# A change to a kernel

A Trainium2 kernel in raw Bass. Each change is traced through the code before it is run; then its result is given, and at the end why.

## The inputs

From the reference program:

~~~python
kernel_name = 'mk_prb_d1_jaxref_r8_5d4ddb'
_drawn_inputs = setup_inputs
def setup_inputs(seed: int=0):
    np.random.seed(seed)
    _w = jnp.asarray
    def _L0_attn_setup():
        import jax, jax.numpy as jnp
        import numpy as np
        B, S, D = (2, 256, 128)
        H, DH = (16, 64)
        SCALE = DH ** (-0.5)
        key = jax.random.key(seed)
        ks = jax.random.split(key, 5)
        def w(k, shape):
            return jax.random.normal(k, shape, dtype=jnp.float32) * 0.02
        return {'x': jax.random.normal(ks[0], (B, S, D), dtype=jnp.float32), 'Wq': w(ks[1], (D, H * DH)), 'Wk': w(ks[2], (D, H * DH)), 'Wv': w(ks[3], (D, H * DH)), 'Wo': w(ks[4], (H * DH, D)), 'bo': jnp.zeros((D,), dtype=jnp.float32)}
    _L0_attn_in = _L0_attn_setup()
    def _L0_ffn_setup():
        import jax, jax.numpy as jnp
        import numpy as np
        B, T, D, E = (4, 128, 128, 8)
        HD = 4 * D
        key = jax.random.key(seed)
        k1, k2, k3, k4 = jax.random.split(key, 4)
        std = 0.5 * D ** (-0.5)
        bound = 3.0 ** 0.5 * std
        x = jax.random.normal(k1, (B, T, D), dtype=jnp.float32)
        router_w = jax.random.normal(k2, (E, D), dtype=jnp.float32) * 0.02
        expert_fc = jax.random.uniform(k3, (E, D, HD), dtype=jnp.float32, minval=-bound, maxval=bound)
        expert_proj = jax.random.normal(k4, (E, D, HD), dtype=jnp.float32) * 0.02
        return {'x': x, 'router_w': router_w, 'expert_fc': expert_fc, 'expert_proj': expert_proj}
    _L0_ffn_in = _L0_ffn_setup()
    _d = {'L0_attn_x': _L0_attn_in['x'], 'L0_attn_Wq': _L0_attn_in['Wq'], 'L0_attn_Wk': _L0_attn_in['Wk'], 'L0_attn_Wv': _L0_attn_in['Wv'], 'L0_attn_Wo': _L0_attn_in['Wo'], 'L0_attn_bo': _L0_attn_in['bo'], 'L0_ffn_router_w': _L0_ffn_in['router_w'], 'L0_ffn_expert_fc': _L0_ffn_in['expert_fc'], 'L0_ffn_expert_proj': _L0_ffn_in['expert_proj']}
    _x0 = _d['L0_attn_x']
    _d['L0_attn_x'] = jax.random.normal(jax.random.fold_in(jax.random.key(seed), 1), (1, 2048, 128), dtype=_x0.dtype)
    del _x0
    return _d
def setup_inputs(seed=0):
    import zlib
    import numpy as np
    out = dict(_drawn_inputs(seed))
    spreads = {'L0_attn_bo': (0.0, 0.316)}
    factors = {'L0_attn_Wq': 8.0, 'L0_attn_Wk': 8.0, 'L0_attn_Wv': 8.0, 'L0_attn_Wo': 8.0}
    for name, (base, spread) in spreads.items():
        noise = np.random.default_rng([zlib.crc32(name.encode()), seed]).standard_normal(out[name].shape)
        drawn = base * np.exp(spread * noise) if base else spread * noise
        out[name] = jnp.asarray(drawn.astype(out[name].dtype))
    for name, factor in factors.items():
        out[name] = (out[name] * factor).astype(out[name].dtype)
    return out
~~~

## The kernel

This version passes the check below. Parts that the changes do not touch are left out, as marked.

~~~python
from contextlib import ExitStack
import numpy as np
import concourse.bass as bass
from concourse import mybir
F32 = mybir.dt.float32
F32R = mybir.dt.float32r
U32 = mybir.dt.uint32
I32 = mybir.dt.int32
ALU = mybir.AluOpType
ACT = mybir.ActivationFunctionType
AX = mybir.AxisListType
S, D, H, DH = 2048, 128, 16, 64
E, HD = 8, 512
P = 128
NT = S // P
QB = 512
JB = S // QB
TB = QB // P
PAIRS = H // 2
NB = PAIRS * JB
NC = HD // P
SCALE = DH ** -0.5
EPS = 1e-5
class Lin:
    def __init__(self, off, coef=0, i=None):
        self.off, self.coef, self.i = off, (coef if i is not None else 0), i
    def __add__(self, k):
        return Lin(self.off + k, self.coef, self.i)
    def __sub__(self, k):
        return self + (-k)
    def __floordiv__(self, k):
        assert self.coef % k == 0
        return Lin(self.off // k, self.coef // k, self.i)
    def __mod__(self, k):
        assert self.coef % k == 0
        return self.off % k
    def place(self, a, r=0):
        v = a * self.off + r
        return v if self.i is None else self.i * (a * self.coef) + v
    def times(self, a, r=0):
        assert self.i is None or a * self.off + r >= 1
        return self.place(a, r)
def wait(eng, sem, value):
    if isinstance(value, int) and value <= 0:
        return
    eng.wait_ge(sem, value)
def address(eng, value):
# ... lines 48 to 63 stand in the diff
def layer(nc, x, wq, wk, wv, wo, bo, router_wT, fc, projT, out):
    with ExitStack() as ctx:
        def sb(name, shape, dt=F32):
            return ctx.enter_context(nc.sbuf_tensor(name, shape, dt))
        def sem(name):
            return ctx.enter_context(nc.semaphore(name))
        def bank(name, n=1):
            return ctx.enter_context(nc.psum_tensor(name, [P, n * QB], F32))
        Y = sb("Y", [P, NT, D])
        xT, xhi, xlo = sb("xT", [P, S]), sb("xhi", [P, S], F32R), sb("xlo", [P, S], F32R)
        ident, ones = sb("ident", [P, P]), sb("ones", [P, P])
        own = [slice(0, DH), slice(DH, P)]
# ... lines 76 to 84 stand in the diff
        wo_s = [sb(f"wo{k}", [P, D]) for k in range(2)]
        EX = [[sb(f"ex{h}{k}", [P, QB]) for k in range(SLOTS)] for h in range(2)]
        acc = [[sb(f"acc{h}{k}", [P, QB]) for k in range(2)] for h in range(2)]
        xn = V[1]
        back = xT[:, :].rearrange("p (t d) -> p t d", d=D)
        halves, mean_var = sb("halves", [P, NT, 6]), sb("mean_var", [P, NT, 2])
        std, rstd = sb("std", [P, NT]), sb("rstd", [P, NT])
        bob, eps = sb("bob", [P, D]), sb("eps", [P, 1])
        rw = sb("rw", [P, E])
        top, slot = sb("top", [P, NT]), sb("slot", [P, NT], U32)
        tiles_of, end, first_tile = (sb(n_, [P, E]) for n_ in ("tiles_of", "end", "first_tile"))
        owner, owner_i = sb("owner", [P, TILES]), sb("owner_i", [P, TILES], I32)
# ... lines 97 to 109 left out
        on = osb
        mx, nm = sb("mx", [P, 2, UNITS]), sb("nm", [P, 2, 2 * TB])
        mrow = sb("mrow", [2 * TB, P], F32R)
        MB_all, SB_all = bank("MB", 3), bank("SB", 3)
        MB, SB = ([a[:, k * QB:(k + 1) * QB] for k in range(3)] for a in (MB_all, SB_all))
        OB, XB = bank("OB"), bank("XB")
        t_s, t_m, t_pv, t_q, t_k, t_v, t_den, t_wo, t_nm = (
            sem(f"t_{n}") for n in ("s", "m", "pv", "q", "k", "v", "den", "wo", "nm"))
        a_e, a_o, a_q, a_k, a_w, a_v, a_nm, a_den = (
            [sem("a_e0"), sem("a_e1")], *(sem(f"a_{n}") for n in ("o", "q", "k", "w", "v", "nm", "den")))
        v_m, v_nm, v_q, v_k, v_w, v_rd, v_y = (
            sem(f"v_{n}") for n in ("m", "nm", "q", "k", "w", "rd", "y"))
        sums = [[sem(f"sum{h}_{k}") for k in range(2)] for h in range(2)]
        g_on, g_k0, a_k0, d_one = sem("g_on"), sem("g_k0"), sem("a_k0"), sem("d_one")
        d_x, d_c = [sem(f"d_x{j}") for j in range(JB)], sem("d_c")
        v_half, v_mv, a_std, v_rs, v_xn, t_x, a_x, g_lo, g_y, g_i, g_z = (sem(n_) for n_ in (
            "v_half", "v_mv", "a_std", "v_rs", "v_xn", "t_x", "a_x", "g_lo", "g_y", "g_i", "g_z"))
        a_q0 = sem("a_q0")
        t_lg, t_rk, v_r, v_mask, v_slot, v_own, d_sort = (
            sem(n_) for n_ in ("t_lg", "t_rk", "v_r", "v_mask", "v_slot", "v_own", "d_sort"))
# ... lines 130 to 136 stand in the diff
        v_y0 = sem("v_y0")
        d_out = sem("d_out")
        QD, KD = 6 * 16, 6 * 16
        def unit(n, kt, h):
            g = UNITS + 2 * kt + h + LEAD
            return n + g // UNITS, g % UNITS
        def units(n, kt, h):
            g = 2 * kt + h
            if n.off == 0 and g < 2 * (LEAD - MIDDLE):
                return [(n + 1, MIDDLE + 2 * g), (n + 1, MIDDLE + 2 * g + 1)] if g < LEAD - MIDDLE else \
# ... lines 147 to 175 stand in the diff
            for n in range(1, NB):
                block(Lin(n))
            last()
# ... lines 179 to 195 stand in the diff
            return a.unsqueeze(2).to_broadcast([P, a.shape[1], n])
        def under(a, n):
            return a.unsqueeze(1).to_broadcast([P, n, a.shape[1]])
        def has_tile(n):
            return TILE0 <= n.off < TILE0 + TILES
        with nc.Block() as block:
            @block.sync
            def _(sp):
# ... lines 204 to 208 left out
                def load_wo(pair):
                    rows = bass.ds(address(sp, pair.place(P)), P)
                    if pair.i is not None or pair.off:
                        wait(sp, t_wo, pair.times(JB, 1 - JB))
                    sp.dma_start(wo_s[pair % 2][:, :], wo[rows, :]).then_inc(d_wo[pair % 2], 16)
# ... lines 214 to 232 stand in the diff
                    for h in range(2):
                        copy(K1[0][h][other[h], q], K1[0][h][own[h], q], d_k0[c])
# ... lines 235 to 245 stand in the diff
                    e = sp.value_load(owner_i[0:1, bass.ds(r.place(1), 1)], min_val=0, max_val=E - 1)
                    sp.dma_start(tok[:, :], sorted_x[bass.ds(r.place(P), P), :]).then_inc(d_tile, 16)
                    sp.dma_start(w1[:, :], fc[bass.ds(e, 1), :, :].rearrange("e d h -> d (e h)")).then_inc(d_tile, 16)
                    sp.dma_start(w2[:, :, :], projT[bass.ds(e, 1), :, :].rearrange("e (c p) d -> p (e c) d", p=P))\
                      .then_inc(d_tile, 16)
                def store_tile(r):
                    wait(sp, a_res, r.times(1, 1))
                    sp.dma_start(sorted_y[bass.ds(r.place(P), P), :], res[:, :]).then_inc(d_res, 16)
                def first():
# ... lines 255 to 257 left out
                    load_w(Lin(0))
# ... lines 259 to 263 left out
                    load_w(Lin(1))
                    load_wo(Lin(0))
                    sp.wait_ge(d_q0, 32)
                    sp.wait_ge(a_q0, 1)
                    sp.sem_inc(d_q[0], QD)
                    for c in range(JB):
                        sp.wait_ge(d_k0[c], 32)
                    sp.wait_ge(g_k0, 2 * JB)
# ... lines 272 to 278 stand in the diff
                    sp.dma_start(sorted_x.rearrange("(r p) d -> p r d", p=P), under(res[:, :], TILES)).then_inc(d_res, 16)
                    place_max(Lin(0))
                def one(n):
                    pair = n // JB
                    if n % JB == 1:
                        if before(n, NB - 2 * JB):
                            load_w(pair + 2)
# ... lines 286 to 295 stand in the diff
                    if spread[1]:
# ... lines 297 to 308 stand in the diff
                        sp.wait_ge(v_y, NB - JB + j + 1)
                        sp.wait_ge(v_back, j + 1)
                        sp.dma_start(chunk(ov, j), chunk(Y, j)).then_inc(d_out, 16)
                    for q in range(TB):
                        k = NT - TB + q
                        sp.wait_ge(v_y, NB + q)
# ... lines 315 to 318 left out
            def _(pool):
                def add(n, kt, h):
                    a, done = acc[h][n % 2], sums[h][n % 2]
                    wait(pool, a_e[h], n.times(NT, kt + 1))
                    if kt == 1:
                        src = EX[h][0]
                    else:
                        wait(pool, done, added(n, kt - 1))
                        src = a
                    pool.tensor_tensor(a[:, :], src[:, :], EX[h][ex_slot(kt)][:, :], ALU.add).then_inc(done, 1)
# ... lines 329 to 337 left out
                def low_x(j):
                    q = slice(j * QB, (j + 1) * QB)
                    pool.wait_ge(a_x, j + 1)
                    pool.tensor_tensor(xlo[:, q], xT[:, q], xhi[:, q], ALU.subtract).then_inc(g_lo, 1)
                def low_k0(c):
                    q = slice(c * QB, (c + 1) * QB)
                    pool.wait_ge(a_k, c + 1)
                    for h in range(2):
                        pool.tensor_tensor(K2[0][h][own[h], q], EX[0][c][own[h], :], K1[0][h][own[h], q], ALU.subtract)                            .then_inc(g_k0, 1)
# ... lines 347 to 351 left out
                def fetch_results(ks):
                    pool.wait_ge(d_res, 16 * (TILES + 1))
                    pool.wait_ge(t_v, NB)
                    for k in ks:
                        pool.indirect_dma_start(back[:, k, :], None, sorted_y, indexed(k)).then_inc(d_back, 16)
                def first():
# ... lines 358 to 370 left out
                    for a, n, step, base in ((falling, E, -1, E), (tokens_in, NT, P, 0), (tile_no, TILES, 1, 0)):
                        ins = pool.iota(a[:, :], [[step, n]], base=base, channel_multiplier=0,
                                        allow_small_or_imprecise_dtypes=True)
                    ins.then_inc(g_i, 1)
                    pool.wait_ge(g_i, 6)
                    k_zeros, q_zeros = ([t[h][other[h], :] for t in ts for h in range(2)] for ts in (K2, Q2))
                    def zero(z):
                        pool.memset(z.bitcast(F32), 0.0).then_inc(g_z, 1)
                    for z in k_zeros[:2] + q_zeros[:2]:
                        zero(z)
                    pool.wait_ge(g_z, 4)
# ... lines 382 to 385 left out
                    pool.wait_ge(g_z, 6)
# ... lines 387 to 391 left out
                    for c in range(JB):
                        low_k0(c)
# ... lines 394 to 400 stand in the diff
                        pool.tensor_tensor(chunk(Y, j), chunk(Y, j), under(bob[:, :], TB), ALU.add).then_inc(g_y, 1)
                def one(n):
                    for kt in range(1, NT):
                        if kt == AT_ON and not (n.i is None and n.off == 0):
                            normalise(n - 1)
                        if kt == AT_UP + 1 and has_tile(n):
                            square(n - TILE0)
                        if on_pool(n, kt):
                            add(n, kt, 0)
                        add(n, kt, 1)
                        if (n.off, kt) in SORT:
                            sort_tokens((SORT.index((n.off, kt)),))
                        if (n.off, kt) in FETCH:
                            fetch_results((FETCH.index((n.off, kt)),))
                schedule(pool, first, one, lambda: None)
            @block.scalar
            def _(act):
                def exps(n, kt):
                    for h in range(2):
                        wait(act, t_s, n.times(2 * NT, 2 * kt + h + 1))
                        old = slot_before(n, kt)
# ... lines 422 to 428 stand in the diff
                    wait(act, t_q, pair.times(JB, -JB))
                    act.activation(whi[k][:, :, :], wraw[k][:, 0:2, :], ACT.Copy).then_inc(a_w, 1)
                def high_q(m):
                    wait(act, t_q, m.times(1, 1))
# ... lines 433 to 448 stand in the diff
                            wait(act, d_sort, 16 * NT)
                        wait(act, t_pv, pair.times(NT * JB, 1 - NT * JB))
                        act.activation(V[pair % 2][:, c * TB:(c + 1) * TB, :].rearrange("p t d -> p (t d)"), XB[:, :],
                                       ACT.Copy).then_inc(a_v, 1)
                def max_rows(m):
# ... lines 454 to 460 stand in the diff
                    wait(act, t_pv, n.times(NT, NT))
                    act.activation(osb[:, :], OB[:, :], ACT.Copy).then_inc(a_o, 1)
                def take_sums(n):
                    wait(act, t_den, n.times(1, 1))
                    act.activation(rd[:, :], XB[:, :], ACT.Copy).then_inc(a_den, 1)
                def root(j):
                    c = slice(j * TB, (j + 1) * TB)
# ... lines 468 to 470 left out
                def turned(j):
                    q = slice(j * QB, (j + 1) * QB)
                    act.wait_ge(t_x, j + 1)
                    act.activation(xhi[:, q], TX[j][:, :], ACT.Copy)
                    act.activation(xT[:, q], TX[j][:, :], ACT.Copy).then_inc(a_x, 1)
                def high_k0(c):
                    act.wait_ge(t_k, c + 1)
                    for h in range(2):
                        ins = act.activation(K1[0][h][own[h], c * QB:(c + 1) * QB], START[c][own[h], :], ACT.Copy)
                    ins.then_inc(a_k0, 1)
                    act.activation(EX[0][c][:, :], START[c][:, :], ACT.Copy).then_inc(a_k, 1)
                def high_q0():
                    act.wait_ge(t_q, 1)
                    for h in range(2):
                        ins = act.activation(Q1[0][h][own[h], :], START_Q[own[h], :], ACT.Copy, scale=SCALE)
                    ins.then_inc(a_q, 1)
                def copy_q0():
                    act.wait_ge(a_q, 1)
                    for h in range(2):
                        ins = act.activation(Q2[0][h][own[h], :], Q1[0][h][own[h], :], ACT.Copy)
                    ins.then_inc(a_q0, 1)
                def copy_tokens(r):
                    wait(act, t_tok, r.times(1, 1))
                    act.activation(tokT[:, :], XB[:, 0:P], ACT.Copy).then_inc(a_tok, 1)
                def rectify(r):
                    wait(act, t_up, r.times(1, 1))
                    act.activation(up[:, :], XB[:, :], ACT.Relu).then_inc(a_up, 1)
                def take_result(r):
                    wait(act, t_down, r.times(1, 1))
                    wait(act, d_res, r.times(16, 16))
                    act.activation(res[:, :], XB[:, 0:D], ACT.Copy).then_inc(a_res, 1)
                def first():
# ... lines 503 to 518 left out
                    for u in range(UNITS // 2):
                        if u == 5:
                            high_k0(3)
                        if u in BETWEEN:
                            kind, c = BETWEEN[u]
# ... lines 524 to 528 left out
                def one(n):
                    for kt in range(NT):
# ... lines 531 to 540 left out
                        if kt == 0 and n % JB == 0 and before(n, NB - JB):
                            split_w(n // JB + 1)
                        if kt == 0 and not (n.i is None and n.off == 0):
# ... lines 544 to 546 left out
                        if kt == AT_DEN and not (n.i is None and n.off == 0):
                            take_sums(n - 1)
                        if kt == AT_T and before(n, NB - 1):
                            max_rows(n + 1)
                schedule(act, first, one, lambda: take_o(Lin(NB - 1)))
            @block.vector
            def _(dve):
# ... lines 554 to 560 stand in the diff
                    dve.tensor_reduce(mx[:, 0, u:u + JB + 1:JB], PAIR[p % 2].rearrange("p (a k) -> p a k", a=2), AX.X,
                                      ALU.max).then_inc(v_m, 2)
                def minus_max(m):
                    wait(dve, v_m, m.times(UNITS, UNITS))
                    wait(dve, t_nm, m.times(1, -1))
                    dve.tensor_reduce(nm[:, m % 2, :], mx[:, m % 2, :].rearrange("p (a b) -> p a b", b=JB), AX.X,
                                      ALU.max, negate=True).then_inc(v_nm, 1)
                def add(n, kt):
                    a = acc[0][n % 2]
                    wait(dve, a_e[0], n.times(NT, kt + 1))
                    if kt == 1:
                        src = EX[0][0]
                    else:
                        wait(dve, sums[0][n % 2], added(n, kt - 1))
# ... lines 575 to 587 stand in the diff
                    dve.tensor_tensor(wlo[k][:, :, :], wraw[k][:, 0:2, :], whi[k][:, :, :], ALU.subtract).then_inc(v_w, 1)
                def statistics(j):
                    tiles = range(j * TB, (j + 1) * TB)
                    dve.wait_ge(d_x[j], 16)
                    for k in tiles:
                        ins = dve.bn_stats(halves[:, k, :], Y[:, k, :])
                    ins.then_inc(v_half, 1)
                    dve.wait_ge(v_half, j + 1)
                    for k in tiles:
                        ins = dve.bn_aggr(mean_var[:, k, :], halves[:, k, :])
                    ins.then_inc(v_mv, 1)
                def rows(j):
                    c = slice(j * TB, (j + 1) * TB)
# ... lines 601 to 603 left out
                    for k in range(j * TB, (j + 1) * TB):
                        ins = dve.tensor_scalar(xn[:, k, :], Y[:, k, :], mean_var[:, k, 0:1], rstd[:, k:k + 1],
                                                ALU.subtract, ALU.mult)
                    ins.then_inc(v_xn, 1)
# ... lines 608 to 614 stand in the diff
                def step(ins):
                    routed[0] += 1
                    ins.then_inc(v_r, 1)
                    dve.wait_ge(v_r, routed[0])
                def choose():
                    logit = XB[:, 0:NT * E].rearrange("p (t e) -> p e t", e=E)
# ... lines 621 to 623 left out
                    step(dve.tensor_reduce(top[:, :], by_tile, AX.X, ALU.max))
                    step(dve.tensor_tensor(pick[:, :, :], logit, under(top[:, :], E), ALU.is_equal))
                    step(dve.tensor_tensor(pick[:, :, :], pick[:, :, :], over(falling[:, :], NT), ALU.mult))
                    step(dve.tensor_reduce(top[:, :], pick[:, :, :].rearrange("p e t -> p t e"), AX.X, ALU.max))
                    dve.tensor_tensor(mask[:, :, :], pick[:, :, :], under(top[:, :], E), ALU.is_equal).then_inc(v_mask, 1)
                def rank(part):
                    if part == 0:
                        count_tokens()
                    elif part == 1:
                        first_tiles()
                    else:
                        find_slots()
# ... lines 636 to 646 left out
                def first_tiles():
# ... lines 648 to 652 left out
                    step(dve.scalar_tensor_tensor(out=place[:, :, :], in0=over(first_tile[:, :], NT), scalar=float(P),
                                                  in1=place[:, :, :], op0=ALU.mult, op1=ALU.add))
                def find_slots():
                    step(dve.tensor_tensor(place[:, :, :], place[:, :, :], mask[:, :, :], ALU.mult))
                    step(dve.tensor_reduce(top[:, :], place[:, :, :].rearrange("p e t -> p t e"), AX.X, ALU.add))
                    dve.tensor_copy(slot[:, :], top[:, :]).then_inc(v_slot, 1)
                def find_owners():
                    step(dve.tensor_tensor(past[:, :, :], over(tile_no[:, :], E), under(end[:, :], TILES), ALU.is_ge))
                    step(dve.tensor_reduce(owner[:, :], past[:, :, :], AX.X, ALU.add))
                    dve.tensor_scalar(owner_i[:, :], owner[:, :], float(E - 1), None, ALU.min).then_inc(v_own, 1)
                def take_back(j):
                    dve.wait_ge(d_back, 16 * NT)
                    dve.wait_ge(v_y, NB - 2)
# ... lines 666 to 676 stand in the diff
                    dve.reciprocal(rd[:, cols], rd[:, cols]).then_inc(v_rd, 1)
                def sum_up(n):
                    wait(dve, t_wo, n.times(1, 1))
                    if n.off == NB - 2:
                        dve.wait_ge(v_back, JB)
                    y = Y[:, (n % JB) * TB:(n % JB + 1) * TB, :].rearrange("p t d -> p (t d)")
                    dve.tensor_tensor(y, XB[:, :], y, ALU.add).then_inc(v_y, 1)
                def first():
# ... lines 685 to 687 left out
                    low_w(Lin(0))
# ... lines 689 to 694 left out
                    for p in range(UNITS // 2):
                        maxima_pair(p)
                        if p in BETWEEN:
                            kind, c = BETWEEN[p]
# ... lines 699 to 706 left out
                def one(n):
                    start = n.i is None and n.off == 0
                    for kt in range(NT):
# ... lines 710 to 712 left out
                        if kt == AT_NM and before(n, NB - 1):
                            minus_max(n + 1)
                        if kt in AT_KV and before(n, NB - JB):
                            kind, pair, c = kv_jobs(n)[AT_KV.index(kt)]
                            if kind == "k":
                                low_k(pair, c)
                        for m in q_jobs(n, kt):
# ... lines 720 to 736 stand in the diff
                            take_back(BACK.index(kt))
                        if kt == AT_WO:
                            if start:
                                dve.wait_ge(g_y, JB)
                            else:
                                sum_up(n - 1)
                def last():
                    def sum_head(q, h):
                        y = Y[:, NT - TB + q, :]
                        if h == 0:
                            dve.wait_ge(v_back, JB)
                            dve.wait_ge(t_wo, NB + q // 2)
                        else:
                            dve.wait_ge(v_y0, q + 1)
                        dve.scalar_tensor_tensor(out=y, in0=LAST[q // 2][h][:, q * P:(q + 1) * P], scalar=rd[:, 2 * q + h:2 * q + h + 1],
                                                 in1=y, op0=ALU.mult, op1=ALU.add).then_inc((v_y0, v_y)[h], 1)
                    dve.wait_ge(t_den, NB)
                    dve.reciprocal(rd[:, 0:2 * TB], XB[:, 0:2 * TB]).then_inc(v_rd, 1)
                    dve.wait_ge(v_rd, 2 * (NB - 1) + 1)
# ... lines 756 to 762 left out
            def _(pe):
# ... lines 764 to 781 left out
                def ranks():
# ... lines 783 to 787 left out
                    pe.matmul(XB[:, NT * E:2 * NT * E], ones[:, :], chosen, start=True, stop=True).then_inc(t_rk, 1)
                def turn_tokens(r):
                    take_spare(a_tok, r.times(1, 1))
                    wait(pe, d_tile, r.times(48, 48))
                    pe.transpose(XB[:, 0:P], tok[:, :], ident[:, :]).then_inc(t_tok, 1)
                def expert_up(r):
                    take_spare(a_up, r.times(1, 1))
                    wait(pe, a_tok, r.times(1, 1))
                    for c in range(NC):
                        mm = pe.matmul(XB[:, c * P:(c + 1) * P], w1[:, c * P:(c + 1) * P], tokT[:, :], start=True, stop=True)
                    mm.then_inc(t_up, 1)
                def expert_down(r):
                    take_spare(a_res, r.times(1, 1))
                    wait(pe, g_hid, r.times(1, 1))
                    for c in range(NC):
# ... lines 803 to 829 stand in the diff
                    for a in range(2):
                        u = ORDER[2 * p + a]
                        h, q, c = u // (TB * JB), u // JB % TB, u % JB
                        mm = pe.matmul(PAIR[p % 2][:, a * QB:(a + 1) * QB], Q1[0][h][:, q * P:(q + 1) * P],
                                       K1[0][h][:, c * QB:(c + 1) * QB], start=True, stop=True)
                    mm.then_inc(t_m, 2)
                def times_v(n, kt, tiles):
                    for h in range(2):
                        wait(pe, a_e[h], n.times(NT, kt + tiles))
                    if kt == 0:
                        wait(pe, a_o, n.times(1))
                        wait(pe, a_v, (n // JB).times(JB, JB))
                    for k in range(kt, kt + tiles):
                        for h in (0, 1) if (k - kt) % 2 == 0 else (1, 0):
                            mm = pe.matmul(OB[own[h], :], V[(n // JB) % 2][:, k, own[h]], EX[h][ex_slot(k)][:, :],
                                           start=(k == 0), stop=(k == NT - 1))
                    mm.then_inc(t_pv, tiles)
# ... lines 847 to 886 left out
                def turn_max(m):
                    if m.off == 0:
                        pe.wait_ge(a_k, JB)
# ... lines 890 to 894 left out
                    pe.transpose(bank[0:2 * TB, 0:P], nm[:, m % 2, :], ident[:, :]).then_inc(t_nm, 1)
                def first():
                    pe.wait_ge(g_i, 4)
                    def first_k(c):
# ... lines 899 to 901 left out
                        if c == 3:
                            pe.wait_ge(a_k, 1)
# ... lines 904 to 914 left out
                    pe.wait_ge(d_q0, 32)
                    for p in range(UNITS // 2):
# ... lines 917 to 921 left out
                        if p in BETWEEN:
                            kind, c = BETWEEN[p]
# ... lines 924 to 934 left out
                def one(n):
                    start = n.i is None and n.off == 0
                    for kt in range(NT):
# ... lines 938 to 943 left out
                        if has_tile(n):
                            if kt == AT_TOK:
                                turn_tokens(n - TILE0)
                            if kt == AT_UP:
                                expert_up(n - TILE0)
                            if kt == AT_DOWN:
                                expert_down(n - TILE0)
                        if kt in AT_KV and before(n, NB - JB):
                            make_kv(*kv_jobs(n)[AT_KV.index(kt)])
                        for m in q_jobs(n, kt):
                            make_q(m)
                        if kt == AT_WO and not start:
                            project(n - 1)
                        if kt == AT_T and before(n, NB - 1):
# ... lines 958 to 970 stand in the diff
                    take_spare(v_rd, 2 * (NB - 1) + 1)
                    for h in range(2):
                        wait(pe, sums[h][n % 2], added(n, NT - 1))
                    for q in range(TB):
                        for h in range(2):
                            mm = pe.matmul(XB[:, 2 * q + h:2 * q + h + 1], acc[h][n % 2][:, q * P:(q + 1) * P], ones[:, 0:1],
                                           start=True, stop=True)
                    mm.then_inc(t_den, 1)
                    pe.wait_ge(a_o, NB)
                    pe.wait_ge(v_m, UNITS * NB)
# ... lines 981 to 987 left out
def kernel(L0_attn_x, L0_attn_Wq, L0_attn_Wk, L0_attn_Wv, L0_attn_Wo, L0_attn_bo, L0_ffn_router_w, L0_ffn_expert_fc,
# ... lines 989 to 992 left out
    ins = {
# ... lines 994 to 997 left out
    ins = {n: np.ascontiguousarray(a) for n, a in ins.items()}
# ... lines 999 to 1003 left out
~~~

## The check

Each version is built for the chip and then run in the instruction-level simulator with its race detector on. The run must end, and the outputs must be finite and agree with the reference within bounds. A version can fail by a data race, a semaphore race, a deadlock, NaN or inf, wrong values, a read of memory that it has not written, or a refusal by the build. The simulator fills memory that was never written with NaN and refuses most reads of bytes that still belong to an earlier tile.

## Change 1, to the kernel above

~~~diff
--- before.py
+++ after.py
@@ -48,16 +48,17 @@
     return value if isinstance(value, int) else eng.snap(value)
 LEAD = 8
 UNITS = 2 * TB * JB
-SLOTS = 6
-BATCH = 4
-AT_DEN, AT_KV, AT_Q, AT_WO, AT_NM, AT_T = 4, (1, 9), 7, 11, 11, 12
-AT_INV, AT_ON = (4, 8), 9
-AT_TOK, AT_UP, AT_DOWN = 2, 3, 6
+SLOTS = 9
+BATCH = 8
+QS = 3
+AT_DEN, AT_KV, AT_Q, AT_WO, AT_NM, AT_T = 8, (1, 9), 5, 13, 11, 12
+AT_INV, AT_ON = 8, 10
+AT_TOK, AT_UP, AT_DOWN = 2, 3, 10
 TILES = NT + E - 1
 TILE0 = 3
-AT_Q2, AT_RANK = 2, 3
-AT_PLACE, AT_OWN = (4, 8, 12), (1, 12)
-SORT = [(0, kt) for kt in range(13, NT)] + [(1, kt) for kt in range(1, 14)]
+AT_RANK = 7
+AT_PLACE, AT_OWN = 8, (1, 0)
+SORT = [(0, kt) for kt in range(10, NT)] + [(1, kt) for kt in range(1, 11)]
 FETCH = [(n, kt) for n in (NB - 4, NB - 3) for kt in (2, 4, 6, 8, 11, 14)] + [(NB - 2, kt) for kt in range(1, 8, 2)]
 BACK = (12, 13, 14, 15)
 assert FETCH[0][0] >= TILE0 + TILES and len(SORT) == len(FETCH) == NT
@@ -76,9 +77,9 @@
         other = [slice(DH, P), slice(0, DH)]
         maxrow = [slice(DH, DH + 1), slice(0, 1)]
         K1, K2 = ([[sb(f"{n}_{k}{h}", [P, S], F32R) for h in range(2)] for k in range(2)] for n in ("K1", "K2"))
-        Q1, Q2 = ([[sb(f"{n}_{k}{h}", [P, QB], F32R) for h in range(2)] for k in range(JB)] for n in ("Q1", "Q2"))
+        Q1, Q2 = ([[sb(f"{n}_{k}{h}", [P, QB], F32R) for h in range(2)] for k in range(QS)] for n in ("Q1", "Q2"))
         V = [sb(f"V{k}", [P, NT, P]) for k in range(2)]
-        qhi, qlo, khi, klo = (sb(n, [P, QB], F32R) for n in ("qhi", "qlo", "khi", "klo"))
+        high, low = (sb(n, [P, QB], F32R) for n in ("high", "low"))
         wraw = [sb(f"wraw{k}", [P, 3, P]) for k in range(2)]
         whi = [sb(f"whi{k}", [P, 2, P], F32R) for k in range(2)]
         wlo = [sb(f"wlo{k}", [P, 2, P], F32R) for k in range(2)]
@@ -130,7 +131,7 @@
         d_tile, t_tok, t_up, t_down, a_tok, a_up, a_res, g_hid, d_res, d_back, v_back = (
             sem(n_) for n_ in ("d_tile", "t_tok", "t_up", "t_down", "a_tok", "a_up", "a_res", "g_hid", "d_res",
                                "d_back", "v_back"))
-        d_q, d_nm = ([sem(f"d_{n}{k}") for k in range(JB)] for n in ("q", "nm"))
+        d_q, d_nm = ([sem(f"d_{n}{k}") for k in range(QS)] for n in ("q", "nm"))
         d_k, d_w, d_wo = ([sem(f"d_{n}{k}") for k in range(2)] for n in ("k", "w", "wo"))
         d_k0 = [sem(f"d_k0{c}") for c in range(JB)]
         d_q0 = sem("d_q0_")
@@ -147,29 +148,48 @@
                     [(n + 1, LEAD + g)]
             m, u = unit(n, kt, h)
             return [(m, u)] if before(m, NB) else []
-        def in_ring(i):
-            return i if i < 2 else (i + 1) % 3
+        def bank_of(n, i):
+            return (UNITS * n.off + i) % 3
         def ring_before(n, i):
-            return (n - 1, {0: 29, 1: 30, 4: 31}[i]) if i in (0, 1, 4) else (n, i - (2 if i < 4 else 3))
+            return (n, i - 3) if i >= 3 else (n - 1, i - 3 + UNITS)
+        def on_dve(n):
+            k = n.off
+            if k == NB - 1:
+                return {t: [t] for t in range(1, NT)}
+            if k == NB - 2:
+                return {8: [5, 6], 12: [9, 10, 11, 12], 13: [13], 14: [14], NT: [15]}
+            if k == 0:
+                return {NT: [12, 13, 14, 15]}
+            if k == 1:
+                return {8: [4, 5, 6], NT: [12, 13, 14, 15]}
+            return {8: [5, 6], NT: [12, 13, 14, 15] if k >= FETCH[0][0] else [13, 14, 15]}
         def on_pool(n, kt):
-            if n.off == NB - 1 or (n.off == NB - 2 and kt >= 9):
-                return False
-            return kt % BATCH == 1 or (kt % BATCH == 2 and n.off != 1)
+            return all(kt not in tiles for tiles in on_dve(n).values())
         def ex_slot(kt):
-            return SLOTS - 1 if kt == NT - 1 else kt % (SLOTS - 1)
+            return SLOTS - 1 if kt == BATCH else kt % BATCH
         def slot_before(n, kt):
-            if kt == NT - 1:
+            if kt % BATCH == 0:
                 return n - 1, kt
-            return (n, kt - SLOTS + 1) if kt >= SLOTS - 1 else (n - 1, kt + NT - SLOTS)
+            return (n, kt - BATCH) if kt > BATCH else (n - 1, kt + BATCH)
+        def batches(n, kt):
+            if n.off == NB - 1:
+                now = {4: [(n, 0, 4)], 8: [(n, 4, 4)], 12: [(n, 8, 4)], NT - 1: [(n, 12, 3)]}
+            else:
+                now = {8: [(n, 0, 8)]}
+            if n.off == NB - 2:
+                now[12] = [(n, 8, 4)]
+            if n.off == NB - 1:
+                now[0] = [(n - 1, 12, 4)]
+            elif n.off:
+                now[0] = [(n - 1, 8, 8)]
+            return now.get(kt, [])
         def added(n, kt):
             return (n // 2).times(NT - 1, max(kt, 1))
         def kv_jobs(n):
             j = n % JB
             return [("k" if j < 2 else "v", n // JB + 1, 2 * (j % 2) + c) for c in range(2)]
         def q_jobs(n, kt):
-            if n.i is None and n.off == 0:
-                return [Lin(2)] * (kt == AT_Q2) + [Lin(3)] * (kt == AT_WO)
-            return [n + 3] * (kt == AT_Q and before(n, NB - 3))
+            return [n + 2] * (kt == AT_Q and before(n, NB - 2))
         def schedule(eng, first, block, last):
             first()
             block(Lin(0))
@@ -179,17 +199,26 @@
         def before(n, limit):
             return n.i is not None or n.off < limit
         def q_ready(eng, m):
-            wait(eng, d_q[m % JB], (m // JB).times(QD, QD))
+            wait(eng, d_q[m % QS], (m // QS).times(QD, QD))
         BETWEEN = {0: ("v", 0), 2: ("v", 1), 4: ("v", 2), 6: ("v", 3), 8: ("q", 1),
                    9: ("r", 0), 11: ("r", 1), 13: ("r", 2), 15: ("r", 3)}
         TX = [MB[0], MB[1], SB[0], SB[1]]
         START_Q, START = MB[2], [OB, SB[2], MB[2], OB]
         PAIR = [a[:, 0:2 * QB] for a in (MB_all, SB_all)]
-        EARLY, MIDDLE = 2, 5
+        EARLY, MIDDLE = 3, 5
         ORDER = [r * JB + c for c in range(JB) for r in range(2 * TB)]
         LAST = [SB[0:2], MB[0:2]]
         def k_ready(eng, pair):
             wait(eng, d_k[pair % 2], (pair // 2).times(JB * KD, JB * KD))
+        def staging_free(eng, n, kind, c=0):
+            k_job = n % JB < 2 and before(n, NB - JB)
+            if kind == "q" and k_job:
+                pair, c = n // JB + 1, 2 * (n % JB)
+                wait(eng, d_k[pair % 2], (pair // 2).times(JB * KD, (c + 1) * KD))
+            elif kind == "q" or c % 2 == 0:
+                q_ready(eng, n + 1)
+            else:
+                q_ready(eng, n + 2)
         def chunk(a, j):
             return a[:, j * TB:(j + 1) * TB, :]
         def over(a, n):
@@ -214,19 +243,19 @@
                 def copy(dst, src, s):
                     sp.dma_start(dst.bitcast(F32), src.bitcast(F32)).then_inc(s, 16)
                 def spread_q(m):
-                    k = m % JB
+                    k = m % QS
                     wait(sp, v_q, m.times(1, 1))
                     for h in range(2):
-                        copy(Q1[k][h][own[h], :], qhi[own[h], :], d_q[k])
-                        copy(Q2[k][h][own[h], :], qhi[own[h], :], d_q[k])
-                        copy(Q1[k][h][other[h], :], qlo[own[h], :], d_q[k])
+                        copy(Q1[k][h][own[h], :], high[own[h], :], d_q[k])
+                        copy(Q2[k][h][own[h], :], high[own[h], :], d_q[k])
+                        copy(Q1[k][h][other[h], :], low[own[h], :], d_q[k])
                 def spread_k(pair, c):
                     k, q = pair % 2, slice(c * QB, (c + 1) * QB)
                     wait(sp, v_k, pair.times(JB, c + 1 - JB))
                     for h in range(2):
-                        copy(K1[k][h][own[h], q], khi[own[h], :], d_k[k])
-                        copy(K1[k][h][other[h], q], khi[own[h], :], d_k[k])
-                        copy(K2[k][h][own[h], q], klo[own[h], :], d_k[k])
+                        copy(K1[k][h][own[h], q], high[own[h], :], d_k[k])
+                        copy(K1[k][h][other[h], q], high[own[h], :], d_k[k])
+                        copy(K2[k][h][own[h], q], low[own[h], :], d_k[k])
                 def spread_k0(c):
                     q = slice(c * QB, (c + 1) * QB)
                     sp.wait_ge(a_k0, c + 1)
@@ -235,11 +264,11 @@
                 def spread_q0():
                     sp.wait_ge(v_q, 1)
                     for h in range(2):
-                        copy(Q1[0][h][other[h], :], qlo[own[h], :], d_q0)
+                        copy(Q1[0][h][other[h], :], low[own[h], :], d_q0)
                 def place_max(m):
-                    k = m % JB
+                    k = m % QS
                     wait(sp, a_nm, m.times(1, 1))
-                    wait(sp, g_z, 4 + 2 * JB)
+                    wait(sp, g_z, 4 + 2 * QS)
                     for h in range(2):
                         copy(Q2[k][h][maxrow[h], :], mrow[h * TB:(h + 1) * TB, :], d_nm[k])
                 def load_tile(r):
@@ -272,7 +301,7 @@
                     sp.sem_inc(d_k[0], JB * KD)
                     spread_q(Lin(1))
                     sp.wait_ge(g_i, 5)
-                    sp.wait_ge(g_z, 4 + 2 * JB)
+                    sp.wait_ge(g_z, 4 + 2 * QS)
                     for h in range(2):
                         for k in range(2):
                             sp.dma_start(K2[k][h][maxrow[h], :].bitcast(F32), ones[0:NT, :]).then_inc(d_one, 16)
@@ -286,10 +315,6 @@
                     spread = kv_jobs(n) if before(n, NB - JB) and n % JB < 2 else [None, None]
                     if spread[0]:
                         spread_k(*spread[0][1:])
-                    if has_tile(n):
-                        store_tile(n - TILE0)
-                    if has_tile(n + 1) and n.off >= TILE0:
-                        load_tile(n + 1 - TILE0)
                     for kt in range(NT):
                         for m in q_jobs(n, kt):
                             spread_q(m)
@@ -297,12 +322,15 @@
                         spread_k(*spread[1][1:])
                     if n % JB == 1 and before(n, NB - JB):
                         load_wo(pair + 1)
+                    if has_tile(n):
+                        store_tile(n - TILE0)
+                    if before(n, NB - 1):
+                        place_max(n + 1)
                     if n.off == TILE0 - 1:
                         sp.wait_ge(d_sort, 16 * NT)
                         sp.wait_ge(v_own, 1)
-                        load_tile(Lin(0))
-                    if before(n, NB - 1):
-                        place_max(n + 1)
+                    if has_tile(n + 1):
+                        load_tile(n + 1 - TILE0)
                 def last():
                     ov = out.rearrange("o (t p) d -> p (o t) d", p=P)
                     for j in range(JB - 1):
@@ -394,7 +422,7 @@
                     pool.wait_ge(g_k0, 2 * JB)
                     for z in q_zeros[4:] + k_zeros[2:]:
                         zero(z)
-                    pool.wait_ge(g_z, 4 + 2 * JB)
+                    pool.wait_ge(g_z, 4 + 2 * QS)
                     pool.wait_ge(d_c, 32)
                     for j in range(JB):
                         pool.wait_ge(v_xn, j + 1)
@@ -422,7 +450,7 @@
                         if old[0].i is not None or old[0].off >= 0:
                             wait(act, t_pv, old[0].times(NT, old[1] + 1))
                             wait(act, sums[h][old[0] % 2], added(*old))
-                        act.activation(EX[h][ex_slot(kt)][:, :], SB[in_ring(2 * kt + h)][:, :], ACT.Exp).then_inc(a_e[h], 1)
+                        act.activation(EX[h][ex_slot(kt)][:, :], SB[bank_of(n, 2 * kt + h)][:, :], ACT.Exp).then_inc(a_e[h], 1)
                 def split_w(pair):
                     k = pair % 2
                     wait(act, d_w[k], (pair // 2).times(48, 48))
@@ -433,16 +461,13 @@
                     if m.off == 1:
                         act.wait_ge(d_q0, 32)
                     else:
-                        q_ready(act, m - 1)
-                    act.activation(qhi[:, :], XB[:, :], ACT.Copy, scale=SCALE).then_inc(a_q, 1)
+                        staging_free(act, m - 2, "q")
+                    act.activation(high[:, :], XB[:, :], ACT.Copy, scale=SCALE).then_inc(a_q, 1)
                 def kv(kind, pair, c):
                     if kind == "k":
                         wait(act, t_k, pair.times(JB, c + 1))
-                        if c:
-                            wait(act, d_k[pair % 2], (pair // 2).times(JB * KD, c * KD))
-                        else:
-                            k_ready(act, pair - 1)
-                        act.activation(khi[:, :], XB[:, :], ACT.Copy).then_inc(a_k, 1)
+                        staging_free(act, Lin((pair - 1).times(JB, c // 2)), "k", c)
+                        act.activation(high[:, :], XB[:, :], ACT.Copy).then_inc(a_k, 1)
                     else:
                         wait(act, t_v, pair.times(JB, c + 1))
                         if pair.off == 1:
@@ -454,7 +479,7 @@
                     wait(act, t_nm, m.times(1, 1))
                     if not (m.i is None and m.off == 0):
                         old = m - 1
-                        wait(act, d_nm[old % JB], (old // JB).times(32, 32))
+                        wait(act, d_nm[old % QS], (old // QS).times(32, 32))
                     nm_bank = OB if m.off == 0 else XB
                     act.activation(mrow[:, :], nm_bank[0:2 * TB, 0:P], ACT.Copy).then_inc(a_nm, 1)
                 def take_o(n):
@@ -554,7 +579,7 @@
                 def maxima(m, i, u=None):
                     u = i if u is None else u
                     wait(dve, t_m, m.times(UNITS, i + 1))
-                    dve.tensor_reduce(mx[:, m % 2, u:u + 1], MB[in_ring(i)][:, :], AX.X, ALU.max).then_inc(v_m, 1)
+                    dve.tensor_reduce(mx[:, m % 2, u:u + 1], MB[bank_of(m, i)][:, :], AX.X, ALU.max).then_inc(v_m, 1)
                 def maxima_pair(p):
                     u = ORDER[2 * p]
                     dve.wait_ge(t_m, 2 * p + 2)
@@ -575,13 +600,8 @@
                         src = a
                     dve.tensor_tensor(a[:, :], src[:, :], EX[0][ex_slot(kt)][:, :], ALU.add).then_inc(sums[0][n % 2], 1)
                 def add_own(n, kt):
-                    for t in range(max(kt - BATCH + 1, 1), kt + 1):
-                        if not on_pool(n, t):
-                            add(n, t)
-                    if kt == 0 and before(n - 1, NB) and not (n.i is None and n.off == 0):
-                        for t in range(NT - BATCH + 1, NT):
-                            if not on_pool(n - 1, t):
-                                add(n - 1, t)
+                    for t in on_dve(n).get(kt, []):
+                        add(n, t)
                 def low_w(pair):
                     k = pair % 2
                     wait(dve, a_w, pair.times(1, 1))
@@ -608,7 +628,7 @@
                 def low_q0():
                     dve.wait_ge(a_q, 1)
                     for h in range(2):
-                        ins = dve.scalar_tensor_tensor(out=qlo[own[h], :], in0=START_Q[own[h], :], scalar=SCALE,
+                        ins = dve.scalar_tensor_tensor(out=low[own[h], :], in0=START_Q[own[h], :], scalar=SCALE,
                                                        in1=Q1[0][h][own[h], :], op0=ALU.mult, op1=ALU.subtract)
                     ins.then_inc(v_q, 1)
                 routed = [0]
@@ -666,11 +686,11 @@
                     dve.tensor_tensor(chunk(Y, j), chunk(Y, j), chunk(back, j), ALU.add).then_inc(v_back, 1)
                 def low_q(m):
                     wait(dve, a_q, m.times(1, 1))
-                    dve.scalar_tensor_tensor(out=qlo[:, :], in0=XB[:, :], scalar=SCALE, in1=qhi[:, :],
+                    dve.scalar_tensor_tensor(out=low[:, :], in0=XB[:, :], scalar=SCALE, in1=high[:, :],
                                              op0=ALU.mult, op1=ALU.subtract).then_inc(v_q, 1)
                 def low_k(pair, c):
                     wait(dve, a_k, pair.times(JB, c + 1))
-                    dve.tensor_tensor(klo[:, :], XB[:, :], khi[:, :], ALU.subtract).then_inc(v_k, 1)
+                    dve.tensor_tensor(low[:, :], XB[:, :], high[:, :], ALU.subtract).then_inc(v_k, 1)
                 def invert(n, part):
                     cols = slice(part * QB // 2, (part + 1) * QB // 2)
                     wait(dve, a_den, n.times(1, 1))
@@ -720,17 +740,15 @@
                             low_q(m)
                         if kt == 0 and n % JB == 0 and before(n, NB - JB):
                             low_w(n // JB + 1)
-                        if n.off == NB - 1:
-                            if kt == 0:
-                                add_own(n, kt)
-                            else:
-                                add(n, kt)
-                        elif kt % BATCH == 0:
-                            add_own(n, kt)
-                        if kt in AT_INV and not start:
-                            invert(n - 1, AT_INV.index(kt))
-                        if start and kt in AT_PLACE:
-                            rank(AT_PLACE.index(kt))
+                        if kt == 0 and not start:
+                            add_own(n - 1, NT)
+                        add_own(n, kt)
+                        if kt == AT_INV and not start:
+                            invert(n - 1, 0)
+                            invert(n - 1, 1)
+                        if start and kt == AT_PLACE:
+                            for part in range(3):
+                                rank(part)
                         if (n.off, kt) == AT_OWN:
                             find_owners()
                         if n.off == NB - 2 and kt in BACK:
@@ -803,27 +821,33 @@
                         mm = pe.matmul(XB[:, 0:D], hid[:, c * P:(c + 1) * P], w2[:, c, :], start=(c == 0), stop=(c == NC - 1))
                     mm.then_inc(t_down, 1)
                 def scores(n, kt, h):
-                    par, k, keys = (n // JB) % 2, n % JB, slice(kt * P, (kt + 1) * P)
-                    tile = SB[in_ring(2 * kt + h)]
+                    par, k, keys = (n // JB) % 2, n % QS, slice(kt * P, (kt + 1) * P)
+                    tile = SB[bank_of(n, 2 * kt + h)]
                     m, i = ring_before(n, 2 * kt + h)
-                    wait(pe, a_e[i % 2], m.times(NT, i // 2 + 1))
+                    if m.off >= 0:
+                        wait(pe, a_e[i % 2], m.times(NT, i // 2 + 1))
                     if kt == 0 and h == 0:
                         q_ready(pe, n)
                     pe.matmul(tile[:, :], K1[par][h][:, keys], Q1[k][h][:, :], start=True, stop=False)
                     if kt == 0 and h == 0:
-                        wait(pe, d_nm[k], (n // JB).times(32, 32))
+                        wait(pe, d_nm[k], (n // QS).times(32, 32))
                         wait(pe, d_one, 64)
                     pe.matmul(tile[:, :], K2[par][h][:, keys], Q2[k][h][:, :], start=False, stop=True).then_inc(t_s, 1)
                 def max_unit(m, i, u=None):
                     u = i if u is None else u
                     h, q, c = u // (TB * JB), u // JB % TB, u % JB
-                    par, k = (m // JB) % 2, m % JB
+                    par, k = (m // JB) % 2, m % QS
                     m0, i0 = ring_before(m, i)
-                    wait(pe, v_m, m0.times(UNITS, i0 + 1))
+                    if m.off > 1 or i >= 3:
+                        wait(pe, v_m, m0.times(UNITS, i0 + 1))
+                    elif i == 0:
+                        pe.wait_ge(a_k, 3)
+                    else:
+                        pe.wait_ge(v_m, UNITS - 2)
                     if i == 0 and (m.i is not None or m.off):
                         q_ready(pe, m)
                         k_ready(pe, m // JB)
-                    pe.matmul(MB[in_ring(i)][:, :], Q1[k][h][:, q * P:(q + 1) * P],
+                    pe.matmul(MB[bank_of(m, i)][:, :], Q1[k][h][:, q * P:(q + 1) * P],
                               K1[par][h][:, c * QB:(c + 1) * QB], start=True, stop=True).then_inc(t_m, 1)
                 def max_pair(p):
                     wait(pe, v_m, 2 * p - 2)
@@ -958,13 +982,8 @@
                             turn_max(n + 1)
                         if kt == AT_DEN and not start:
                             denominators(n - 1)
-                        if kt % BATCH == 0:
-                            if kt:
-                                times_v(n, kt - BATCH, BATCH)
-                            elif not start:
-                                times_v(n - 1, NT - BATCH, BATCH)
-                        if kt == NT - 1 and n.i is None and n.off == NB - 1:
-                            times_v(n, NT - BATCH, BATCH - 1)
+                        for m, tile, tiles in batches(n, kt):
+                            times_v(m, tile, tiles)
                 def last():
                     times_v(Lin(NB - 1), NT - 1, 1)
                     n = Lin(NB - 1)
~~~

### Trace

1. The hunks, in order.
 - Constants: SLOTS 9, BATCH 8, QS 3, AT_DEN 8, AT_Q 5, AT_WO 13, AT_INV 8, AT_ON 10, AT_DOWN 10, AT_RANK 7, AT_PLACE 8, and a new SORT. FETCH and BACK = (12, 13, 14, 15) stay.
 - Buffers: Q1/Q2 get three sets, and qhi/khi and qlo/klo merge into `high` and `low`. Semaphores d_q and d_nm are indexed modulo 3.
 - Helpers: `bank_of`, `ring_before`, `on_dve`, `on_pool`, `ex_slot`, `slot_before`, `batches`, `q_jobs` (n + 2), EARLY 3, `staging_free`.
 - SP: spreads read `high`/`low`; store_tile, place_max and load_tile are reordered.
 - Pool: g_z target 4 + 2*QS.
 - ACT: exp banks and staging waits.
 - DVE: maxima banks, grouped adds, and invert and rank in one step each.
 - PE: ring waits, Q sets, times_v batches.

2. Do the PSUM rings hold? UNITS = 32 and `bank_of` is (32n + i) % 3. Unit i has the same bank as i - 3, and for i < 3 the same as (n-1, i+29), since 32(n-1)+i+29 = 32n+i-3. Block 1 units 0, 1, 2 use MB[2], MB[0], MB[1]. MB[2] last held START[2], and `pe.wait_ge(a_k, 3)` covers its copy. MB[0:2] last held pair 14, whose reduce brings v_m to 30 = UNITS - 2. At block 2 unit 0 the wait is 32 + 30 = 62, the count of (1, 29). The ring closes. The lines that use EARLY are left out.

3. Are the EX slots right? Tiles 0..7 use slots 0..7, tile 8 uses slot 8, and 9..15 use 1..7. `slot_before(n, 9)` is (n, 1), (n, 3) gives (n-1, 11), and (n, 8) gives (n-1, 8): each is the true predecessor. exps(n, 9) waits for t_pv 16n + 2; `now = {8: [(n, 0, 8)]}` makes it 16n + 8 and needs only exps 0..7. The second batch of n runs at kt 0 of n + 1. In block 31 the batches are (30,12,4), (0,4), (4,4), (8,4), (12,3), and one tile in last(): 16 tiles for block 31. Block 30 has 8 + 4 + 4. The counts close.

4. Can the add chain stall? In a middle block DVE takes 5, 6 at kt 8 and 13..15 at kt 0 of the next block, while Pool takes 1..4 and 7..12. exps(n, 13) needs sum 5, and the DVE group at kt 8 needs only exps up to 6. exps(n+1, 5) needs sum 13, which DVE makes at kt 0. No cycle appears. In block 30, group 12 holds 9..12 and kt 13, 14 hold one each; tile 15 comes at kt 0 of block 31. All 15 adds occur.

5. Do three Q sets suffice? spread_q(n+2) overwrites set (n-1)%3. Its v_q wait follows make_q in block n on PE, after the scores of n-1, and the Trainium skill's TensorE page has matmuls complete in program order. d_q waits are 96(m//3 + 1); set 0 gets its first 96 from sem_inc. d_nm gets 32 per block. The zeroing ends at 4 + 6 = 10: the last group has two Q and two K views on top of the 6 waited for earlier. These close.

6. Is `high` free at each overwrite? In block 0: k chunk 0 at kt 1, q(2) at kt 5, k chunk 1 at kt 9. q(2) waits d_k[1] >= 96, and chunk 1 waits q_ready(2). In block 1, chunk 2 calls `q_ready(eng, n + 1)`, which is q(2) again, while the last reader of `high` is the spread of chunk 1. No printed wait reached before that ACT write needs d_k[1] >= 192. The same gap lies at q(4) in block 2, after chunk 3: it waits only q_ready(3).

7. Does anything else order that read? SP issues place_max(1) after spread_k(1, 1), and scores(1, 0, 0) waits for d_nm[1] >= 32 before the chunk 2 matmuls. That proves completion of place_max only. The Trainium skill's DMA page says completion is not FIFO per issuing engine, so chunk 1's reads are not proved complete. This is a possible data race. Its report depends on whether the checker credits one queue's DMAs with order; in time the place_max completion makes an actual overlap unlikely.

8. XB users by kt: kv 1, tokens 2, up 3, q 5, denominators 8, kv 9, down 10, turn_max 12, project 13. ranks at 7 in block 0 lies between q and kv. Both inverts at kt 8 precede normalise at 10 and project at 13. The order is sensible; take_spare's body is left out.

9. What else rides on AT_WO = 13? DVE, in one(n), has `if n.off == NB - 2 and kt in BACK: take_back(BACK.index(kt))`, followed by `if kt == AT_WO` with `sum_up(n - 1)`. take_back begins with `dve.wait_ge(v_y, NB - 2)`, where NB = 8 * 4 = 32, so the value is 30. Who has raised v_y by then? sum_up adds 1, and block n runs sum_up(n-1). Block 1 gives 1, block 2 gives 2, block 16 gives 16, block 29 gives 29. In block 30 the next increment is sum_up(29) at kt 13. take_back(0) runs at kt 12.

10. Could another instruction supply the thirtieth? The other printed increment is sum_head with h = 1, in DVE's last(), later still. SP's waits confirm the scale: chunk 0 waits for NB - JB + 1 = 29, the count after sum_up(28), and the last tiles wait from 32 on, after 31 sum_ups and one sum_head. So v_y stands at 29 and DVE, whose stream is in order, waits for an increment that lies behind the wait. With the old AT_WO = 11, sum_up(29) ran at kt 11, before kt 12, and the value was 30. The stall is certain on every schedule: ACT then stops for want of sums, and PE behind it.

11. Is take_back's other wait met? d_back needs 16 * 16. FETCH places 6 + 6 in blocks 28 and 29 and 4 in block 30 at kt 1, 3, 5, 7. SORT has 6 + 10 = 16 entries; find_owners at (1, 0) needs only end and tile_no. Expert tiles: the SP order store, place_max, load at each block's end gives load_tile(0) at block 2 and the next tile after each store. Nothing there changes step 10.

12. Two faults stand. The missing d_k wait on `high` comes earlier in the program, in block 1, but its report depends on how DMA order within a queue is treated. The DVE self-wait in block 30 holds under every schedule: v_y needs 30 at kt 12 and gets it only from kt 13. The forecast is a deadlock, with a reported data race on `high` as the main alternative.

Verdict before the run: it deadlocks (chance of passing: 2 in 100).

### Result

The version failed with a data race.

~~~text
RaceCondition: Single-core race (core 0)
WRITE(high) without proper synchronization with prior op READ(high) that updates d_k1 to 128, but this WRITE only waited on d_k1 >= 96. The prior op is SDMA packets on HWDGE queue of SP (qSPDynamicHW) engines 0,1,2,3,4,5,6,7,8,9,10,11,12,13,14,15 (#49 on engine 0).
Prior Instruction I-123 :  SP DMACopy out=[dt.float32@K1_10_set+131584:[[2048, 64], [1, 512]]] in=[dt.float32@high_set:[[512, 64], [1, 512]]] queue=qSPDynamicHW mode=Copy oob_is_err=True cce_op=AluOpType.bypass single_packet=False ant_dge_precooked=False  update:S[d_k1]+=16
Current Instruction I-3946 : ACT Activation wait:S[d_q2]>=96 out=[dt.float32r@high_set:[[512, 128], [1, 512]]] in=[dt.float32@XB_set:[[512, 128], [1, 512]], 0, 1, 0] func=ActivationFunctionType.Copy  update:S[a_k]++1
Prior Instruction Traceback:
  File
~~~

## Trying a fix

Step 6 found this: ACT's chunk 2 write waits d_q2>=96, leaving only d_k1>=96 against chunk 1's read, which reaches 128. Chunk 2 needs 192; q(4)'s twin, 384. Step 9's stall needs v_y 29, with sum_up(29) waiting for take_back(1). The traceback is cut.

~~~diff
--- before.py
+++ after.py
@@ -212,8 +212,11 @@
             wait(eng, d_k[pair % 2], (pair // 2).times(JB * KD, JB * KD))
         def staging_free(eng, n, kind, c=0):
-            k_job = n % JB < 2 and before(n, NB - JB)
-            if kind == "q" and k_job:
-                pair, c = n // JB + 1, 2 * (n % JB)
-                wait(eng, d_k[pair % 2], (pair // 2).times(JB * KD, (c + 1) * KD))
+            if kind == "q":
+                chunks = {0: 1, 1: 3, 2: 4}.get(n % JB, 0) if before(n, NB - JB) else 0
+            else:
+                chunks = 2 if c == 2 else 0
+            if chunks:
+                pair = n // JB + 1
+                wait(eng, d_k[pair % 2], (pair // 2).times(JB * KD, chunks * KD))
             elif kind == "q" or c % 2 == 0:
                 q_ready(eng, n + 1)
@@ -683,5 +686,5 @@
                 def take_back(j):
                     dve.wait_ge(d_back, 16 * NT)
-                    dve.wait_ge(v_y, NB - 2)
+                    dve.wait_ge(v_y, NB - 3)
                     dve.tensor_tensor(chunk(Y, j), chunk(Y, j), chunk(back, j), ALU.add).then_inc(v_back, 1)
                 def low_q(m):
@@ -698,6 +701,6 @@
                 def sum_up(n):
                     wait(dve, t_wo, n.times(1, 1))
-                    if n.off == NB - 2:
-                        dve.wait_ge(v_back, JB)
+                    if n.off >= NB - 3:
+                        dve.wait_ge(v_back, 2 if n.off == NB - 3 else JB)
                     y = Y[:, (n % JB) * TB:(n % JB + 1) * TB, :].rearrange("p t d -> p (t d)")
                     dve.tensor_tensor(y, XB[:, :], y, ALU.add).then_inc(v_y, 1)
~~~

Each write of high now waits for all six copies of its predecessor; low follows through a_k and a_q. In block 30, v_y reaches 29 before take_back(0), and take_back(1) precedes sum_up(29) at kt 13, so the new wait for v_back 2 is met by earlier work. All counts are reachable and no buffer grows. A pass is likely; the remaining risk is a hidden fault in left-out uses of EARLY or take_spare. Chance of passing: 80 in 100.

The patched version passed the check.

The pass confirms that the counts are reachable and that no further fault appears in the checked run; the patched version was not run on a chip. The patch cures the reuse of `high`, at chunk 2 and at q(4), and keeps the merged buffers, three Q sets and AT_WO = 13. The new `d_k` waits and the wait for `v_back` 2 supply order, while the `v_y` wait is lowered to a count that the stream has already reached. The q(4) and `v_y` hunks were not tested alone, and no run showed the stall itself.

## Why change 1 failed

The deciding rule, from the Trainium skill's DMA page, is that only a full semaphore count proves a DMA complete, and nothing orders the 16 engines. Before the change `khi` was shared by k chunks alone; each write past a pair's first chunk waited for `c * KD`, and the first for `k_ready` of the pair before. A chip can be harmed: K1 could receive chunk 2's data, though the time between makes it unlikely (not run).

For the stall: an in-order stream cannot wait for an increment that it issues later.

The trace in hindsight. Step 12 chose wrongly. Step 6 had the missing wait, but step 12 put "The DVE self-wait in block 30" first because it "holds under every schedule". The checked run met the fault of block 1 first. The race also holds on every schedule: no printed wait proves all of those reads done.

Step 7 left open "whether the checker credits one queue's DMAs with order", and "completion of place_max only" was too narrow: on one engine's queue a later write does follow an earlier read. Counting engines would have settled it before the run. `mrow[h * TB:(h + 1) * TB, :]` has 4 partitions, so its copy uses at most 4 engines, while a 64-partition copy uses 16; 12 engines stay unproved.

Steps 9 and 10 recount correctly, but the failing run stopped before that fault. The patched version waits for 29 instead and makes `sum_up(29)` wait for `take_back(1)`, so the later write to that chunk of Y stays ordered.

To carry over. When two staging buffers become one, list its writes and DMA reads in program order and check that each write is ordered, by its own wait or an earlier one, after all reads of the spread just before it: by the full count of that spread, or of a later copy on the same queue that writes on every engine the spread uses. When a race and a deadlock both stand, rank them by which the run meets first.
